# A change to a kernel

A Trainium2 kernel in raw Bass. Each change is traced through the code before it is run; then its result is given, and at the end why.

## The inputs

From the reference program:

~~~python
kernel_name = 'mk_lm_tower_d1_tok_ids512_r4_b3e938'
~~~

The reference program's inputs, by name, type and shape:

~~~text
x: int32 [32, 96]
L0_tok_emb: float32 [8000, 128]
L0_tok_Wq: float32 [128, 128]
L0_tok_bq: float32 [128]
L0_tok_Wk: float32 [128, 128]
L0_tok_bk: float32 [128]
L0_tok_Wv: float32 [128, 128]
L0_tok_bv: float32 [128]
L0_tok_attn_scale: float32 [128]
L0_tok_Wo: float32 [128, 128]
L0_tok_bo: float32 [128]
L0_tok_g1: float32 [128]
L0_tok_beta1: float32 [128]
L0_tok_W1: float32 [128, 512]
L0_tok_bf1: float32 [512]
L0_tok_W2: float32 [512, 128]
L0_tok_bf2: float32 [128]
L0_tok_g2: float32 [128]
L0_tok_beta2: float32 [128]
L0_attn_Wq: float32 [1024, 128]
L0_attn_Wk: float32 [1024, 128]
L0_attn_Wv: float32 [1024, 128]
L0_attn_Wo: float32 [128, 1024]
L0_ffn_ln1_g: float32 [128]
L0_ffn_ln1_b: float32 [128]
L0_ffn_Wr: float32 [128, 64]
L0_ffn_codebook: float32 [64, 64]
L0_ffn_W1: float32 [64, 128, 512]
L0_ffn_b1: float32 [64, 512]
L0_ffn_W2: float32 [64, 512, 128]
L0_ffn_b2: float32 [64, 128]
L0_ffn_Ws1: float32 [128, 256]
L0_ffn_bs1: float32 [256]
L0_ffn_Ws2: float32 [256, 128]
L0_ffn_bs2: float32 [128]
L0_ffn_ffln_g: float32 [128]
L0_ffn_ffln_b: float32 [128]
L0_ffn_Wf1: float32 [128, 512]
L0_ffn_bf1: float32 [512]
L0_ffn_Wf2: float32 [512, 128]
L0_ffn_bf2: float32 [128]
~~~

## The kernel

This version passes the check below. Parts that the changes do not touch are left out, as marked.

~~~python
from contextlib import ExitStack
import concourse.bass as bass
import numpy as np
from concourse import mybir
F32 = mybir.dt.float32
I32 = mybir.dt.int32
U32 = mybir.dt.uint32
ACT = mybir.ActivationFunctionType
ALU = mybir.AluOpType
AX = mybir.AxisListType
B, N, D = 32, 96, 128
G = 2
PAIRS = B // G
TN = G * N
# ... lines 15 to 17 left out
E, DR, TOPK, DSH = 64, 64, 2, 256
# ... lines 19 to 21 left out
MAXT = -(-((T * TOPK - E) // TILE + E) // RING) * RING
RESULT_LOADS = ((0, 1), (1, 2), (2, PAIRS))
TABN = E * T
# ... lines 25 to 28 left out
CPB = QM // CQ
CH = G * CPB
# ... lines 31 to 44 left out
def wait(eng, sem, value, most=None):
    if known(value):
        if most is not None:
            value = min(value, most)
        if value <= 0:
            return
    eng.wait_ge(sem, value)
# ... lines 52 to 65 left out
def at(n, k, stage, *which):
    p = n - k
    if not known(p) or 0 <= p < PAIRS:
        stage(p, *which)
def program(nc, io, out):
    with ExitStack() as ctx:
        def sb(name, shape, dt=F32):
            return ctx.enter_context(nc.sbuf_tensor(name, shape, dt))
# ... lines 74 to 83 left out
        iota_e = sb("iota_e", [128, E])
# ... lines 85 to 87 left out
        x1bT = sb("x1bT", [D, TN])
# ... lines 89 to 95 left out
        w2 = sb("w2", [D, FC, D])
        spread = sb("spread", [128, PAIRS * G * TOPK * D])
        raw = spread[:, 0:4 * H * D].rearrange("p (a n) -> p a n", a=4)
        mh = sb("mh", [D, H * D])
        vo = sb("vo", [D, H * D])
        wr = sb("wr", [D, DR])
        cbT = sb("cbT", [DR, E])
        ws1 = sb("ws1", [D, DSH])
        ws2 = sb("ws2", [D, SC2, D])
        wf1 = sb("wf1", [D, DFF])
        wf2 = sb("wf2", [D, FC, D])
        cols = sb("cols", [D, 11 + FC + SC2 + FC])
        bq, bk, ascale = cols[:, 0:1], cols[:, 1:2], cols[:, 2:3]
        ln1_g, ln1_b, ffln_g, ffln_b = (cols[:, i:i + 1] for i in range(3, 7))
        bv, g1, beta1, bf2 = (cols[:, i:i + 1] for i in range(7, 11))
        bf1 = cols[:, 11:11 + FC]
        bs1 = cols[:, 11 + FC:11 + FC + SC2]
        fbf1 = cols[:, 11 + FC + SC2:]
        apad = sb("apad", [D, 64])
        neghalf = sb("neghalf", [N, 2 * G])
        bs2q = sb("bs2q", [N, D])
        tok_i = sb("tok_i", [N, B], I32)
        tok_f = sb("tok_f", [N, B])
        neg_f = sb("neg_f", [N, B])
        eidx = sb("eidx", [N, B], I32)
        choice = sb("choice", [N, B * TOPK], I32)
        res = sb("res", [N, PAIRS, G, D])
        hall = sb("hall", [D, PAIRS, TN])
        gaps = sb("gaps", [N, PAIRS * G])
        gap_e = sb("gap_e", [N, PAIRS * G])
        wts = sb("wts", [N, PAIRS, G * TOPK])
        tid_now = sb("tid_now", [N, G * TOPK], I32)
        slot_now = sb("slot_now", [N, G * TOPK], I32)
        hm = sb("hm", [N, G, D])
# ... lines 130 to 136 stand in the diff
        p1 = sb("p1", [128, SPLIT, N])
        p1T = sb("p1T", [N, G, N])
        x1 = sb("x1", [N, G, D])
        x1h = sb("x1h", [N, G, D])
        x1T = sb("x1T", [D, TN])
        hid = sb("hid", [D, FC, TN])
        xg = sb("xg", [N, G, D])
        h0 = sb("h0", [N, G, D])
        xa = sb("xa", [N, G, D])
        xaT = sb("xaT", [D, TN])
        gT = sb("gT", [D, H, TN])
        vv = sb("vv", [N, G, H * D])
        pr_all = sb("pr", [128, G * H, N])
        pr = pr_all[0:N, :, :]
        sentinel = pr_all[:, :, :].rearrange("p a n -> p (a n)").bitcast(I32)
        prT = sb("prT", [N, G * H, N])
        mx2 = sb("mx2", [N, G * H])
        es2 = sb("es2", [N, G * H])
        rs2 = sb("rs2", [N, G * H])
        h1n = sb("h1n", [N, G, D])
        tn = sb("tn", [N, G, D])
        rT = sb("rT", [DR, TN])
        top = sb("top", [N, G, 8])
        topi = sb("topi", [N, G, 8], U32)
        topf = sb("topf", [N, G * TOPK])
        oh = sb("oh", [N, G, TOPK, E])
        ohs = sb("ohs", [N, G, E])
        cums = sb("cums", [N, G, E])
        cum = cums[:, 0, :]
        rjunk = sb("rjunk", [N, G * TOPK, E])
        rank = sb("rank", [N, G * TOPK])
        slotf = sb("slotf", [N, G * TOPK])
        stat = {n: sb("stat_" + n, [N, G, 6]) for n in ("x1", "x2", "h0", "h1")}
        mv = {n: sb("mv_" + n, [N, G, 2]) for n in ("x1", "x2", "h0", "h1")}
        rstd = {n: sb("rstd_" + n, [N, G]) for n in ("x1", "x2", "h0")}
        ve = {n: sb("ve_" + n, [N, G]) for n in ("x1", "x2", "h0")}
        ve_h = sb("ve_h", [N, 2 * G])
        rstd_h = sb("rstd_h", [N, 2 * G])
        cntf = sb("cntf", [MAXT, E])
        cnti = sb("cnti", [MAXT, E], I32)
        ntf = sb("ntf", [MAXT, E])
        tend = sb("tend", [MAXT, E])
        le = sb("le", [MAXT, E])
        lejunk = sb("lejunk", [MAXT, E])
        tcol = sb("tcol", [MAXT, 8])
        ui = sb("ui", [MAXT, 1], I32)
        tinfo = sb("tinfo", [MAXT, 4])
        ttab = sb("ttab", [1, MAXT + 3], I32)
        trow = sb("trow", [MAXT, 1], I32)
        idrows = sb("idrows", [MAXT, TILE], I32)
        idf = sb("idf", [MAXT, TILE])
        wbuf = sb("wbuf", [D, RING, WCOLS])
        b2buf = sb("b2buf", [TILE, RING, D])
        iall = sb("iall", [TILE, MAXT], I32)
        igather = sb("igather", [TILE, RING], I32)
        iscatter = sb("iscatter", [TILE, RING], I32)
        hrow = [sb(f"hrow{r}", [TILE, D]) for r in range(RING)]
        hbT = sb("hbT", [D, 2, TILE])
        act_h = sb("act_h", [D, 2, DFF])
        eo = [sb(f"eo{r}", [TILE, D]) for r in range(RING)]
        tbuf = sb("tbuf", [D, 2, CW])
        ring = [tbuf[:, 0, :], tbuf[:, 1, :], spread[:, 4 * H * D:4 * H * D + CW],
                wbuf[:, :, :].rearrange("p a n -> p (a n)")[:, 0:CW]]
        er = spread[0:N, :].rearrange("p (a g k d) -> p a g k d", a=PAIRS, g=G, k=TOPK)
        wl = sb("wl", [N, G * TOPK])
        sh = sb("sh", [D, SC2, TN])
        of = sb("of", [N, G, D])
        hm1, hm2, rh, rh2, fn, fT, fh = x1, xs, x1h, xg, xa, xT, hid
        fstat, fmv, fve, frstd = stat["x1"], mv["x1"], ve["x1"], rstd["x1"]
# ... lines 206 to 214 stand in the diff
        p_rank = p_ranks.rearrange("p (g n) -> p g n", g=G)
        p_o = b_o[0:N, 0:G * D].rearrange("p (g n) -> p g n", g=G)
        s = {n: ctx.enter_context(nc.semaphore("s_" + n)) for n in [
            "ids", "ld_a", "ld_b", "late", "consts", "gate", "pool_c", "tab_init", "setup_mm", "setup",
            "raw_mm", "raw_ev", "emb0", "emb1", "emb2", "xs", "kept", "xs_t", "xT", "qk", "qk_ev", "add", "tanh", "score",
            "nmax", "exp1", "p1t", "p1T", "vp", "vp_ev", "att", "x1", "x1h", "x1_t", "x1T", "x1bT", "f", "f_ev", "y2",
            "x2", "h0_rows", "xa", "xa_t", "xaT", "hg", "hg_ev", "hv", "hv_ev", "s2", "s2_ev", "exp2", "rs2", "pn",
            "t2", "t2_ev", "o_init", "o", "h1n", "res", "tn", "tn_t", "hT", "r", "rT", "lg", "routed", "gap",
            "oh", "rank_ps", "rank", "slot", "tid", "scat", "tn_st", "gap_e", "wts", "chain",
            *[f"{m}_{n}" for m in ("var", "rstd") for n in ("x1", "x2", "h0", "h1")],
            "cnt", "tinfo", "trow", "ttab", "idrows", "idf", "ids_t", "iall", "cg", "cs",
            *[f"{n}{r}" for n in ("w", "h", "st") for r in range(RING)],
            "tr", "hbT", "g1", "silu", "g2", "eo",
            *[f"er{i}" for i in range(len(RESULT_LOADS))], "sh_ps", "sh", "ys", "fve", "frstd", "fn", "fT_ps",
            "fT", "f1", "fa", "f2", "of", "out"]}
        s_w, s_h, s_st = ([s[f"{n}{r}"] for r in range(RING)] for n in ("w", "h", "st"))
        BANK_S = [big[1], big[0], big[2], big[0]]
        BANK_T = [big[1], big[2], big[0], big[2]]
        BANK_G = [big[0], big[1], big[2], big[0]]
        BANK_V = [big[1], big[2], big[0], big[1]]
        block = ctx.enter_context(nc.Block())
        def gate(eng, sem, value):
            eng.wait_ge(sem, value)
            eng.sem_inc(s["gate"], 1)
        def turns_less(eng, n):
            at = MAXT + n
            return eng.value_load(ttab[0:1, at:at + 1], min_val=T * TOPK // TILE // RING - n,
                                  max_val=MAXT // RING - n)
        def pair_of(t, p):
            return t[:, bass.ds(p, 1), :, :].rearrange("p a g d -> p (a g) d")
        @block.sync
        def _(sp):
            def load(dst, src, sem):
                sp.dma_start(dst, src).then_inc(sem, 16)
# ... lines 249 to 273 left out
            def store_tokens(p):
                gate(sp, s["tn"], p + 1)
                rows = tok_dram[bass.ds(p * TN * TOPK, TN * TOPK), :]
# ... lines 277 to 284 left out
            def load_tile(u, r, again=True):
# ... lines 286 to 288 left out
                e = sp.value_load(ttab[0:1, bass.ds(t, 1)], min_val=0, max_val=E - 1)
# ... lines 290 to 299 left out
            for i, (first, past) in enumerate(RESULT_LOADS):
                sp.dma_start(er[:, first:past, :, :, :].rearrange("n a g k d -> n (a g) (k d)"),
                             eo_dram[first * TN * TOPK:past * TN * TOPK, :].rearrange(
# ... lines 303 to 313 left out
        def _(pool):
# ... lines 315 to 333 left out
            pool.iota(iota_e[:, :], [[1, E]], base=0, channel_multiplier=0,
# ... lines 335 to 342 left out
                pool.tensor_copy(pair_of(res, p), xs[:, :, :]).then_inc(s["kept"], 1)
            def root(p, n):
                pool.wait_ge(s["var_" + n], p + 1)
                pool.tensor_tensor(rstd[n][:, :], ve[n][:, :], neghalf[:, 0:G], ALU.pow)\
                    .then_inc(s["rstd_" + n], 1)
            def roots_h1(p):
                pool.wait_ge(s["var_h1"], p + 1)
                pool.tensor_tensor(rstd_h[:, :], ve_h[:, :], neghalf[:, :], ALU.pow).then_inc(s["rstd_h1"], 1)
            def normalise(p, k):
                pool.wait_ge(s["rs2"], 4 * p + k + 1)
                v = pr[:, 4 * k:4 * k + 4, :]
                pool.tensor_tensor(v, v, rs2[:, 4 * k:4 * k + 4].unsqueeze(2).to_broadcast([N, 4, N]),
                                   ALU.mult).then_inc(s["pn"], 1)
            def take_ids(p):
                if known(p) and p == 0:
                    pool.wait_ge(s["tab_init"], 16)
                if not (known(p) and p == 0):
                    gate(pool, s["scat"], p * 16 * G * TOPK)
                pool.tensor_copy(tid_now[:, :], choice[:, bass.ds(p * G * TOPK, G * TOPK)]).then_inc(s["tid"], 1)
                gate(pool, s["slot"], p + 1)
                gate(pool, s["tid"], p + 1)
            def scatter_ids(p, g):
                for k in range(TOPK):
                    j = g * TOPK + k
                    pool.indirect_dma_start(
                        tab_dram, bass.IndirectOffsetOnAxis(ap=slot_now[:, j:j + 1].bitcast(U32), axis=0),
                        tid_now[:, j:j + 1], None, bounds_check=TABN - 1,
                        oob_is_err=False).then_inc(s["scat"], 16)
            def body(n):
                at(n, 2, root, "x2")
                at(n, 3, normalise, 1)
                at(n, 2, root, "h0")
                at(n, 3, normalise, 2)
                at(n, 3, normalise, 3)
# ... lines 377 to 386 stand in the diff
            pool.indirect_dma_start(
                idrows[:, :], None, tab_dram.rearrange("(a b) n -> a (b n)", b=TILE),
                bass.IndirectOffsetOnAxis(ap=trow[:, :].bitcast(U32), axis=0),
                bounds_check=TABN // TILE - 1, oob_is_err=False).then_inc(s["idrows"], 16)
            pool.wait_ge(s["ttab"], 1)
            turns = turns_less(pool, 0)
            pool.wait_ge(s["tn_st"], 16 * TOPK * PAIRS)
            def gather_tile(u, r, again=True):
                t = u * RING + r
                gate(pool, s["cg"], t + 1)
                if again:
                    gate(pool, s["tr"], t - RING + 1)
                pool.indirect_dma_start(
                    hrow[r][:, :], None, tok_dram,
                    bass.IndirectOffsetOnAxis(ap=igather[:, r:r + 1].bitcast(U32), axis=0),
                    bounds_check=TOPK * T - 1, oob_is_err=False).then_inc(s_h[r], 16)
            def scatter_tile(u, r):
                t = u * RING + r
                gate(pool, s["cs"], t + 1)
                gate(pool, s["eo"], t + 1)
                pool.indirect_dma_start(
                    eo_dram, bass.IndirectOffsetOnAxis(ap=iscatter[:, r:r + 1].bitcast(U32), axis=0),
                    eo[r][:, :], None, bounds_check=TOPK * T - 1, oob_is_err=False).then_inc(s_st[r], 16)
            for r in range(RING):
                gather_tile(0, r, again=False)
            gather_tile(1, 0)
            gather_tile(1, 1)
            gather_tile(1, 2)
            scatter_tile(0, 0)
            gather_tile(1, 3)
            scatter_tile(0, 1)
            with pool.Fori(2, turns) as u:
                gather_tile(u, 0)
# ... lines 420 to 443 left out
        def _(act):
            act.preload_act_table(ACT.Exp)
            def tanh(p, c):
                act.wait_ge(s["add"], p * CH + c + 1)
                v = ring[c % TRING]
                act.activation(v, v, ACT.Tanh).then_inc(s["tanh"], 1)
            def xT_copy(p):
                act.wait_ge(s["xs_t"], p + 1)
                act.activation(xT[:, :], b_t[:, 0:TN], ACT.Identity).then_inc(s["xT"], 1)
# ... lines 453 to 457 left out
            def x1T_affine(p):
                act.wait_ge(s["x1_t"], p + 1)
                act.activation(x1T[:, :], b_t[:, 0:TN], ACT.Identity, bias=beta1, scale=g1).then_inc(s["x1T"], 1)
                act.activation(x1bT[:, :], b_t[:, 0:TN], ACT.Identity, bias=b1f2[:, :], scale=g1)\
                    .then_inc(s["x1bT"], 1)
            def relu(p, k):
                act.wait_ge(s["f"], 2 * p + k + 1)
                for j in range(2):
                    c = 2 * k + j
                    last = act.activation(hid[:, c, :], [big[2], big[1]][k][:, j * TN:(j + 1) * TN], ACT.Relu,
                                          bias=bf1[:, c:c + 1])
                last.then_inc(s["f_ev"], 1)
            def xaT_copy(p):
                act.wait_ge(s["xa_t"], p + 1)
                act.activation(xaT[:, :], b_t[:, 0:TN], ACT.Identity).then_inc(s["xaT"], 1)
            def g_copy(p, k):
                act.wait_ge(s["hg"], 4 * p + k + 1)
                act.activation(gT[:, 2 * k:2 * k + 2, :].rearrange("p a n -> p (a n)"),
                               BANK_G[k][:, 0:2 * TN], ACT.Identity).then_inc(s["hg_ev"], 1)
# ... lines 477 to 490 left out
            def hT_affine(p):
                act.wait_ge(s["tn_t"], p + 1)
                act.activation(hall[:, bass.ds(p, 1), :].rearrange("p a n -> p (a n)"), b_t[:, 0:TN],
                               ACT.Identity, bias=ln1_b, scale=ln1_g).then_inc(s["hT"], 1)
            def rT_copy(p):
                act.wait_ge(s["r"], p + 1)
                act.activation(rT[:, :], p_rT, ACT.Identity).then_inc(s["rT"], 1)
# ... lines 498 to 575 left out
            def silu_shared(p):
                act.wait_ge(s["sh_ps"], p + 1)
                for c in range(SC2):
                    last = act.activation(sh[:, c, :], b_t[:, c * TN:(c + 1) * TN], ACT.Silu,
                                          bias=bs1[:, c:c + 1])
                last.then_inc(s["sh"], 1)
            def silu_last(p):
                for c in range(FC):
                    if c % 2 == 0:
                        act.wait_ge(s["f1"], 2 * p + c // 2 + 1)
                    act.activation(fh[:, c, :], big[c // 2][:, (c % 2) * TN:(c % 2 + 1) * TN],
                                   ACT.Silu, bias=fbf1[:, c:c + 1]).then_inc(s["fa"], 1)
            def f_affine(p):
                act.wait_ge(s["fT_ps"], p + 1)
                act.activation(fT[:, :], b_o[:, 0:TN], ACT.Identity, bias=ffln_b, scale=ffln_g)\
# ... lines 591 to 601 left out
            silu_last(PAIRS - 2)
            f_affine(PAIRS - 1)
            silu_last(PAIRS - 1)
        @block.vector
        def _(dve):
            class Chain:
                count, base, first = 0, None, 0
                def __init__(self, links):
                    self.links = links
                def link(self, ins):
                    self.count += 1
                    ins.then_inc(s["chain"], 1)
                def now(self):
                    return self.count if self.base is None else self.base + self.count
                def wait(self):
                    dve.wait_ge(s["chain"], self.now())
                def gate(self):
                    gate(dve, s["chain"], self.now())
                def enter(self, n):
                    self.start, self.first = self.count, n
                def at(self, n):
                    self.base = n * self.links + (self.start - self.first * self.links)
                    self.count = 0
                def leave(self, n):
                    assert self.count == self.links, self.count
                    self.base, self.count = None, self.start + (n - self.first) * self.links
            ch = Chain(DVE_LINKS)
            dve.wait_ge(s["ids"], 16)
            ch.link(dve.tensor_copy(tok_f[:, :], tok_i[:, :]))
            ch.wait()
            ch.link(dve.tensor_scalar(neg_f[:, :], tok_f[:, :], 0.0, float(VOCAB), ALU.is_lt, ALU.mult))
            ch.wait()
            ch.link(dve.tensor_tensor(tok_f[:, :], tok_f[:, :], neg_f[:, :], ALU.add))
            ch.wait()
# ... lines 636 to 655 stand in the diff
                    kv.unsqueeze(1).unsqueeze(1).to_broadcast([D, SPLIT * QG, CQ, N]), ALU.add)\
                    .then_inc(s["add"], 1)
            def x_rows(p):
                if known(p) and p == 0:
                    dve.wait_ge(s["emb0"], 16 * G)
                elif known(p) and p <= 2:
                    dve.wait_ge(s["emb1"], 16 * G * 2)
                else:
                    dve.wait_ge(s["emb2"], 16 * G * (PAIRS - 3))
                wait(dve, s["xs_t"], p)
                wait(dve, s["kept"], p)
                dve.scalar_tensor_tensor(xs[:, :, :], pair_of(res, p), float(np.float32(D) ** np.float32(0.5)),
                                         pe_rows[:, :].unsqueeze(1).to_broadcast([N, G, D]),
                                         ALU.mult, ALU.add).then_inc(s["xs"], 1)
            def setup(p):
                if not (known(p) and p == 0):
                    return
                dve.wait_ge(s["setup_mm"], 1)
                dve.wait_ge(s["ld_b"], 16 * (2 + len(ROWS)))
                dve.tensor_scalar(bs2q[:, :], row["bs2"][:, :], SHARED, None, ALU.mult)
                dve.tensor_copy(wvo[:, :], big[0][:, 0:D])
                ch.link(dve.tensor_tensor(v_bias[:, :], big[0][0:N, D:2 * D], row["bo"][:, :], ALU.add))
                gate(dve, s["chain"], ch.now())
                dve.sem_inc(s["setup"], 1)
            def products(p):
                if not (known(p) and p == 0):
                    return
                for i in range(4):
                    dve.wait_ge(s["raw_mm"], i + 1)
                    bank = [big[0], big[1], big[2], b_o][i]
                    dst = (mh if i < 2 else vo)[:, (i % 2) * 512:(i % 2 + 1) * 512]
                    if i < 2:
                        dve.tensor_scalar(dst, bank[:, :], -SCALE, None, ALU.mult).then_inc(s["raw_ev"], 1)
                    else:
                        dve.tensor_copy(dst, bank[:, :]).then_inc(s["raw_ev"], 1)
            def v_rows(p):
                dve.wait_ge(s["vp"], p + 1)
                wait(dve, s["att"], p)
                dve.tensor_tensor(vrow[:, :, 0:D], p_vp, v_bias[:, :].unsqueeze(1).to_broadcast([N, G, D]),
                                  ALU.add).then_inc(s["vp_ev"], 1)
            def softmax1_max(p):
                dve.wait_ge(s["score"], CH * (p + 1))
# ... lines 698 to 719 left out
            def x1_rows(p):
# ... lines 721 to 724 left out
                for g in range(G):
                    last = dve.scalar_tensor_tensor(x1[:, g, :], p_att[:, g, 0:D], rsum[:, g:g + 1],
                                                    pair_of(res, p)[:, g, :], ALU.mult, ALU.add)
                last.then_inc(s["x1"], 1)
                dve.wait_ge(s["x1"], p + 1)
                variance(p, "x1", x1)
            def x1_norm(p):
                dve.wait_ge(s["rstd_x1"], p + 1)
                for g in range(G):
                    last = dve.tensor_scalar(x1h[:, g, :], x1[:, g, :], mv["x1"][:, g, 0:1], rstd["x1"][:, g:g + 1],
                                             ALU.subtract, ALU.mult)
                last.then_inc(s["x1h"], 1)
            def x2_rows(p):
                dve.wait_ge(s["y2"], p + 1)
                variance(p, "x2", p_y)
                for g in range(G):
                    last = dve.scalar_tensor_tensor(xg[:, g, :], p_y[:, g, :], mv["x2"][:, g, 0:1],
                                                    row["g2"][:, :], ALU.subtract, ALU.mult)
                last.then_inc(s["x2"], 1)
            def x2_norm(p):
                dve.wait_ge(s["rstd_x2"], p + 1)
                dve.wait_ge(s["x2"], p + 1)
                wait(dve, s["o_init"], p)
                for g in range(G):
                    last = dve.scalar_tensor_tensor(h0[:, g, :], xg[:, g, :], rstd["x2"][:, g:g + 1],
# ... lines 750 to 772 left out
            def h1_stats(p):
# ... lines 774 to 788 left out
            def route(p):
                gate(dve, s["lg"], p + 1)
                for g in range(G):
                    last = dve.max(top[:, g, :], p_lg[:, g, :])
                ch.link(last)
                ch.gate()
                for g in range(G):
                    last = dve.max_index(topi[:, g, :], top[:, g, :], p_lg[:, g, :])
# ... lines 797 to 799 left out
            def one_hot(p):
# ... lines 801 to 803 left out
                ch.link(dve.tensor_tensor(
                    oh[:, :, :, :].rearrange("p g k e -> p (g k) e"),
                    iota_e[0:N, :].unsqueeze(1).to_broadcast([N, G * TOPK, E]),
                    topf[:, :].unsqueeze(2).to_broadcast([N, G * TOPK, E]), ALU.is_equal))
# ... lines 808 to 811 left out
            def ranks(p):
                gate(dve, s["rank_ps"], p + 1)
                for g in range(G):
                    for k in range(TOPK):
                        j = g * TOPK + k
                        last = dve.tensor_tensor_reduce(rjunk[:, j, :], p_rank[:, g, :], oh[:, g, k, :], 1.0, 0.0,
                                                        ALU.mult, ALU.add, rank[:, j:j + 1])
                last.then_inc(s["rank"], 1)
                dve.tensor_tensor(cums[:, 0, :], cums[:, 1, :], ohs[:, 1, :], ALU.add)
                dve.wait_ge(s["rank"], p + 1)
                ch.link(dve.scalar_tensor_tensor(slotf[:, :], topf[:, :], float(T), rank[:, :], ALU.mult, ALU.add))
                wait(dve, s["scat"], p * 16 * G * TOPK)
                ch.wait()
                dve.tensor_scalar(slot_now[:, :], slotf[:, :], 1.0, None, ALU.mult).then_inc(s["slot"], 1)
            def body(n):
                at(n, 0, add, 2)
                at(n, 1, softmax1_max)
                at(n, 2, x2_rows)
                at(n, 3, mask_max, 3)
                at(n, 3, inv_sums, 1)
                at(n, 0, add, 3)
                at(n, 1, p1T_copy)
                at(n, 2, x2_norm)
                at(n, 3, inv_sums, 2)
                at(n, 0, add, 4)
                at(n, 0, setup)
                at(n, 2, xa_norm)
                at(n, 3, inv_sums, 3)
                at(n, 4, route)
                at(n, 0, add, 5)
                at(n, -1, x_rows)
                at(n, 1, x1_rows)
                at(n, 4, one_hot)
                at(n, 0, add, 6)
                at(n, 1, x1_norm)
# ... lines 847 to 857 stand in the diff
                at(n, 3, h1_norm)
                at(n, 2, mask_max, 2)
            in_turns(dve, body, ch)
            dve.wait_ge(s["cnt"], 1)
            ch.link(dve.tensor_scalar(cnti[:, :], b_t[0:MAXT, 0:E], float(TILE - 1), None, ALU.add))
            ch.wait()
            ch.link(dve.tensor_scalar(cnti[:, :], cnti[:, :], TILE.bit_length() - 1, None, ALU.logical_shift_right))
            ch.wait()
            ch.link(dve.tensor_copy(ntf[:, :], cnti[:, :]))
            ch.link(dve.memset(cntf[:, :], 1.0))
            ch.wait()
            ch.link(dve.tensor_tensor_scan(tend[:, :], cntf[:, :], ntf[:, :], 0.0, ALU.mult, ALU.add))
            ch.wait()
            ch.link(dve.tensor_scalar(le[:, :], tend[:, :], iota_t[0:MAXT, 0:1], None, ALU.is_le))
            ch.wait()
            ch.link(dve.tensor_reduce(tcol[:, 0:1], le[:, :], AX.X, ALU.add))
            ch.link(dve.tensor_tensor_reduce(lejunk[:, :], le[:, :], ntf[:, :], 1.0, 0.0, ALU.mult, ALU.add,
                                             tcol[:, 1:2]))
            ch.wait()
            ch.link(dve.tensor_scalar(tinfo[:, 0:1], tcol[:, 0:1], float(E - 1), None, ALU.min))
            ch.link(dve.tensor_tensor(tcol[:, 2:3], iota_t[0:MAXT, 0:1], tcol[:, 1:2], ALU.subtract))
            ch.link(dve.tensor_scalar(ui[:, :], tend[:, E - 1:E], float(RING - 1), 1.0 / RING, ALU.add, ALU.mult))
            ch.wait()
            ch.link(dve.scalar_tensor_tensor(tcol[:, 3:4], tinfo[:, 0:1], float(T // TILE), tcol[:, 2:3],
                                             ALU.mult, ALU.add))
            ch.wait()
            dve.tensor_scalar(trow[:, :], tcol[:, 3:4], float(TABN // TILE - 1), None, ALU.min)
            ch.link(dve.tensor_copy(tcol[:, 5:6], ui[:, :]))
            ch.wait()
            ch.link(dve.scalar_tensor_tensor(tcol[:, 6:7], tcol[:, 5:6], float(-RING), tend[:, E - 1:E],
                                             ALU.mult, ALU.add))
            ch.wait()
            ch.link(dve.tensor_scalar(tcol[:, 7:8], tcol[:, 6:7], float(-RING), None, ALU.is_le))
            ch.wait()
# ... lines 892 to 896 left out
            dve.tensor_copy(ttab[0:1, :], b_y[0:1, 0:MAXT + 3]).then_inc(s["ttab"], 1)
# ... lines 898 to 915 left out
            def eo_copy(u, r):
# ... lines 917 to 920 left out
                dve.tensor_tensor(eo[r][:, :], [b_s, b_qk][r % 2][:, 0:D], b2buf[:, r, :], ALU.add)\
# ... lines 922 to 975 left out
            def output(p):
# ... lines 977 to 980 left out
                for g in range(G):
                    last = dve.tensor_tensor(of[:, g, :], [b_s, b_qk][g][0:N, 0:D], rh[:, g, :], ALU.add)
# ... lines 983 to 990 left out
            keep_rh(1)
            ch2.enter(2)
            with dve.Fori(2, PAIRS - 1) as p:
                ch2.at(p)
                mixture(p)
                output(p - 1)
                keep_rh(p)
            ch2.leave(PAIRS - 1)
            mixture(PAIRS - 1)
            output(PAIRS - 2)
            keep_rh(PAIRS - 1)
            output(PAIRS - 1)
        @block.tensor
        def _(pe):
            pe.wait_ge(s["ld_a"], 16 * 5)
            def score(p, c):
                if c == 0:
                    if known(p) and p == 0:
                        pe.wait_ge(s["consts"], 1)
                    wait(pe, s["exp1"], p)
                pe.wait_ge(s["tanh"], p * CH + c + 1)
                g, cc = c // CPB, c % CPB
                t = ring[c % TRING].rearrange("p (s a m n) -> p s a m n", s=SPLIT, a=QG, m=CQ)
                for m in range(CQ):
                    line = QM * g + CQ * cc + m
                    for a in range(QG):
                        last = pe.matmul(b_s[32 * a:32 * a + 32, 0:SPLIT * N], apad[:, 31 - line:63 - line],
                                         t[:, :, a, m, :], start=(line == 0), stop=(line == G * QM - 1))
                last.then_inc(s["score"], 1)
            def xs_turn(p):
                pe.wait_ge(s["xs"], p + 1)
                for g in range(G):
                    last = pe.transpose(b_t[:, g * N:(g + 1) * N], xs[:, g, :], ident[0:N, 0:N])
# ... lines 1024 to 1030 stand in the diff
            def setup(p):
                if not (known(p) and p == 0):
                    return
                pe.wait_ge(s["ld_b"], 16 * (2 + len(ROWS)))
                pe.matmul(big[0][:, 0:D], wvT[:, :], wo[:, :], start=True, stop=True)
                pe.matmul(big[0][0:N, D:2 * D], bv_all[:, :], wo[:, :], start=True, stop=True)\
                    .then_inc(s["setup_mm"], 1)
            def v_rows(p):
# ... lines 1039 to 1045 stand in the diff
            def products(p):
                if not (known(p) and p == 0):
                    return
                pe.wait_ge(s["late"], 16 * 14)
                pe.wait_ge(s["vp_ev"], 1)
                for i in range(4):
                    bank = [big[0], big[1], big[2], b_o][i]
                    for j in range(4):
                        h = (i % 2) * 4 + j
                        a, b = (1, 0) if i < 2 else (2, 3)
                        last = pe.matmul(bank[:, j * D:(j + 1) * D], raw[:, a, h * D:(h + 1) * D],
                                         raw[:, b, h * D:(h + 1) * D], start=True, stop=True)
                    last.then_inc(s["raw_mm"], 1)
            def p1_turn(p):
                pe.wait_ge(s["exp1"], p + 1)
                wait(pe, s["hT"], p - 2)
                for x in range(SPLIT):
                    last = pe.transpose(b_t[0:N, x * 128:(x + 1) * 128], p1[:, x, :], ident[:, :])
                last.then_inc(s["p1t"], 1)
            def attend1(p):
                pe.wait_ge(s["p1T"], p + 1)
                pe.wait_ge(s["vp_ev"], p + 1)
                wait(pe, s["x2"], p)
                for g in range(G):
                    last = pe.matmul(p_att[:, g, :], p1T[:, g, :], vrow[:, g, :], start=True, stop=True)
                last.then_inc(s["att"], 1)
            def x1_turn(p):
                pe.wait_ge(s["x1h"], p + 1)
                wait(pe, s["xT"], p + 3, PAIRS)
                for g in range(G):
                    last = pe.transpose(b_t[:, g * N:(g + 1) * N], x1h[:, g, :], ident[0:N, 0:N])
                last.then_inc(s["x1_t"], 1)
            def ffn1(p, k):
                if k == 0:
                    pe.wait_ge(s["x1T"], p + 1)
                    if known(p) and p == 0:
                        pe.wait_ge(s["raw_ev"], 4)
                    wait(pe, s["hv_ev"], 4 * p - 2)
                else:
                    wait(pe, s["s2_ev"], 4 * p - 3)
                for j in range(2):
                    c = 2 * k + j
                    last = pe.matmul([big[2], big[1]][k][:, j * TN:(j + 1) * TN], w1[:, c * D:(c + 1) * D],
                                     x1T[:, :], start=True, stop=True)
                last.then_inc(s["f"], 1)
# ... lines 1091 to 1096 stand in the diff
                    pe.matmul(p_y[:, g, :], x1bT[:, g * N:(g + 1) * N], ident[:, :], start=True, stop=False)
                    for c in range(FC):
                        last = pe.matmul(p_y[:, g, :], hid[:, c, g * N:(g + 1) * N], w2[:, c, :],
                                         start=False, stop=(c == FC - 1))
                last.then_inc(s["y2"], 1)
            def xa_turn(p):
                pe.wait_ge(s["xa"], p + 1)
                for g in range(G):
                    last = pe.transpose(b_t[:, g * N:(g + 1) * N], xa[:, g, :], ident[0:N, 0:N])
                last.then_inc(s["xa_t"], 1)
            def heads_g(p, k):
                if k == 0:
                    pe.wait_ge(s["xaT"], p + 1)
                    wait(pe, s["t2_ev"], 4 * p - 1)
                elif k == 1:
                    wait(pe, s["hv_ev"], 4 * p)
                elif k == 2:
                    wait(pe, s["t2_ev"], 4 * p)
                else:
                    pe.wait_ge(s["hg_ev"], 4 * p + 1)
                for j in range(2):
                    h = 2 * k + j
                    last = pe.matmul(BANK_G[k][:, j * TN:(j + 1) * TN], mh[:, h * D:(h + 1) * D],
                                     xaT[:, :], start=True, stop=True)
                last.then_inc(s["hg"], 1)
            def heads_v(p, k):
                if k < 3:
                    pe.wait_ge(s["hg_ev"], 4 * p + 2 + k)
                else:
                    pe.wait_ge(s["t2_ev"], 4 * p + 1)
                g = k // 2
                pe.matmul(BANK_V[k][0:N, :], xaT[:, g * N:(g + 1) * N],
                          vo[:, (k % 2) * 512:(k % 2 + 1) * 512], start=True, stop=True).then_inc(s["hv"], 1)
            def scores(p, k):
# ... lines 1131 to 1137 left out
                else:
                    pe.wait_ge(s["s2_ev"], 4 * p + 2)
                g = k // 2
                h = (k % 2) * 4
                pe.matmul(BANK_S[k][0:N, 0:4 * N], xaT[:, g * N:(g + 1) * N], gT[:, h:h + 4, g * N:(g + 1) * N],
                          start=True, stop=True).then_inc(s["s2"], 1)
            def pr_turn(p, k):
                if k == 0:
                    wait(pe, s["f_ev"], 2 * p + 4, 2 * PAIRS)
                else:
                    pe.wait_ge(s["s2_ev"], [0, 4 * p + 3, 4 * p + 4, 4 * p + 4][k])
                    if k == 3:
                        pe.wait_ge(s["t2_ev"], 4 * p + 2)
                pe.wait_ge(s["pn"], 4 * p + k + 1)
                for j in range(4):
                    last = pe.transpose(BANK_T[k][0:N, j * N:(j + 1) * N], pr[:, 4 * k + j, :], ident[0:N, 0:N])
                last.then_inc(s["t2"], 1)
            def o_begin(p):
                wait(pe, s["res"], p)
                pe.matmul(b_o[0:N, 0:G * D], ident[0:N, 0:N], h0[:, :, :].rearrange("p g d -> p (g d)"),
                          start=True, stop=False).then_inc(s["o_init"], 1)
            def attend2(p, k):
                pe.wait_ge(s["t2_ev"], 4 * p + k + 1)
                pe.wait_ge(s["hv_ev"], 4 * p + k + 1)
                g = k // 2
                for h in range((k % 2) * 4, (k % 2) * 4 + 4):
                    last = pe.matmul(p_o[:, g, :], prT[:, g * H + h, :], vv[:, g, h * D:(h + 1) * D],
                                     start=False, stop=(k == 3 and h == H - 1))
                if k == 3:
                    last.then_inc(s["o"], 1)
            def tn_turn(p):
                pe.wait_ge(s["tn"], p + 1)
                for g in range(G):
                    last = pe.transpose(b_t[:, g * N:(g + 1) * N], tn[:, g, :], ident[0:N, 0:N])
# ... lines 1172 to 1178 stand in the diff
                pe.wait_ge(s["rT"], p + 1)
                for g in range(G):
                    last = pe.matmul(p_lg[:, g, :], rT[:, g * N:(g + 1) * N], cbT[:, :], start=True, stop=True)
# ... lines 1182 to 1188 stand in the diff
            def body(n):
                at(n, 3, scores, 3)
                at(n, 3, pr_turn, 0)
                at(n, 3, o_begin)
                at(n, 4, tn_turn)
                at(n, 0, score, 0)
                at(n, 1, p1_turn)
                at(n, 3, pr_turn, 1)
# ... lines 1197 to 1231 stand in the diff
                at(n, 2, scores, 2)
                at(n, 1, ffn2)
                at(n, 0, score, 7)
            in_turns(pe, body)
            pe.wait_ge(s["slot"], PAIRS)
            pe.matmul(b_t[0:MAXT, 0:E], ones[:, 0:MAXT], cum, start=True, stop=True).then_inc(s["cnt"], 1)
            pe.wait_ge(s["tinfo"], 1)
            pe.matmul(b_y[0:1, 0:MAXT], tinfo[:, 0:1], ident[0:MAXT, 0:MAXT], start=True, stop=True)
            for i in range(3):
                last = pe.matmul(b_y[0:1, MAXT + i:MAXT + i + 1], tinfo[:, 1 + i:2 + i],
                                 ident[0:MAXT, 0:1], start=True, stop=True)
            last.then_inc(s["trow"], 1)
            pe.wait_ge(s["idf"], 1)
            pe.transpose(b_o[:, 0:MAXT], idf[:, :], ident[0:MAXT, 0:MAXT]).then_inc(s["ids_t"], 1)
            pe.wait_ge(s["ttab"], 1)
            turns = turns_less(pe, 0)
            def tile_turn(u, r):
                t = u * RING + r
                if not (isinstance(t, int) and t == 0):
                    pe.wait_ge(s["hbT"], t)
                pe.wait_ge(s_h[r], 16 * (u + 1))
                pe.transpose(b_t[:, 0:TILE], hrow[r][:, :], ident[:, :]).then_inc(s["tr"], 1)
            def expert1(u, r):
                t = u * RING + r
                pe.wait_ge(s["hbT"], t + 1)
                pe.wait_ge(s_w[r], 32 * (u + 1))
                for c in range(FC):
                    last = pe.matmul(big[r % 2][:, c * TILE:(c + 1) * TILE], wbuf[:, r, c * D:(c + 1) * D],
                                     hbT[:, r % 2, :], start=True, stop=True)
                last.then_inc(s["g1"], 1)
            def expert2(u, r, before):
                t = u * RING + r
                pe.wait_ge(s["silu"], t + 1)
                if r:
# ... lines 1266 to 1269 left out
                o = [b_s, b_qk][r % 2][:, 0:D]
# ... lines 1271 to 1292 left out
            def shared1(p):
                if not (isinstance(p, int) and p == 0):
                    pe.wait_ge(s["sh"], p)
                for c in range(SC2):
                    last = pe.matmul(b_t[:, c * TN:(c + 1) * TN], ws1[:, c * D:(c + 1) * D],
# ... lines 1298 to 1314 left out
            def last1(p):
# ... lines 1316 to 1318 left out
                for c in range(FC):
                    last = pe.matmul(big[c // 2][:, (c % 2) * TN:(c % 2 + 1) * TN], wf1[:, c * D:(c + 1) * D],
# ... lines 1321 to 1323 left out
            def last2(p):
                if not (isinstance(p, int) and p == 0):
                    pe.wait_ge(s["of"], p)
                for c in range(FC):
                    pe.wait_ge(s["fa"], FC * p + c + 1)
                    for g in range(G):
                        last = pe.matmul([b_s, b_qk][g][0:N, 0:D], fh[:, c, g * N:(g + 1) * N], wf2[:, c, :],
# ... lines 1331 to 1351 left out
def _inputs(inputs):
# ... lines 1353 to 1371 left out
    w2 = f["L0_ffn_W2"].reshape(E, FC, D, D).transpose(0, 2, 1, 3).reshape(E, D, DFF)
    b1 = f["L0_ffn_b1"].reshape(E, FC, D).transpose(0, 2, 1)
# ... lines 1374 to 1395 left out
~~~

## The check

Each version is built for the chip and then run in the instruction-level simulator with its race detector on. The run must end, and the outputs must be finite and agree with the reference within bounds. A version can fail by a data race, a semaphore race, a deadlock, NaN or inf, wrong values, a read of memory that it has not written, or a refusal by the build. The simulator fills memory that was never written with NaN and refuses most reads of bytes that still belong to an earlier tile.

## Change 1, to the kernel above

~~~diff
--- before.py
+++ after.py
@@ -130,7 +130,7 @@
         xs = sb("xs", [N, G, D])
         xT = sb("xT", [D, TN])
         qT = sb("qT", [D, TN])
-        kT = sb("kT", [D, TN])
+        bqk = sb("bqk", [D, 1])
         vrow = sb("vrow", [N, G, VC])
         nmax = sb("nmax", [128, SPLIT])
         rsum = sb("rsum", [N, G])
@@ -206,9 +206,10 @@
         b_s, b_qk, b_o, b_t, b_y = ps("b_s"), ps("b_qk"), ps("b_o"), ps("b_t"), ps("b_y")
         big = [ps("big0"), ps("big1"), ps("big2")]
         p_score = b_s[:, 0:SPLIT * N].rearrange("p (s n) -> p s n", s=SPLIT)
-        p_vp = b_qk[0:N, 0:G * D].rearrange("p (g n) -> p g n", g=G)
-        p_rT = b_qk[0:DR, 0:TN]
-        p_lg = b_qk[0:N, 256:256 + G * E].rearrange("p (g e) -> p g e", g=G)
+        p_k = b_qk[:, TN:2 * TN]
+        p_vp = b_y[0:N, 0:G * D].rearrange("p (g n) -> p g n", g=G)
+        p_rT = b_y[0:DR, 0:TN]
+        p_lg = b_y[0:N, 288:288 + G * E].rearrange("p (g e) -> p g e", g=G)
         p_att = b_y[0:N, 0:G * VC].rearrange("p (g n) -> p g n", g=G)
         p_y = b_y[0:N, 0:G * D].rearrange("p (g n) -> p g n", g=G)
         p_ranks = b_y[0:N, 320:320 + G * E]
@@ -377,10 +378,10 @@
                 at(n, 5, scatter_ids, 1)
                 at(n, 1, root, "x1")
                 at(n, -1, keep_x)
+                at(n, 3, roots_h1)
+                at(n, 2, normalise, 0)
                 at(n, 4, take_ids)
                 at(n, 4, scatter_ids, 0)
-                at(n, 3, roots_h1)
-                at(n, 2, normalise, 0)
             in_turns(pool, body)
             pool.wait_ge(s["scat"], 16 * TOPK * B)
             pool.wait_ge(s["tinfo"], 1)
@@ -636,20 +637,20 @@
             dve.tensor_scalar(eidx[:, :], tok_f[:, :], 0.0, float(VOCAB - 1), ALU.max, ALU.min).then_inc(s["ids"], 1)
             dve.wait_ge(s["ld_a"], 16 * 5)
             dve.tensor_scalar(bv_all[:, :], ident[:, 0:N], 0.0, bv, ALU.mult, ALU.add)
+            dve.tensor_tensor(bqk[:, :], bq, bk, ALU.add)
             dve.tensor_tensor(b1f2[:, :], beta1, bf2, ALU.add)
             dve.wait_ge(s["pool_c"], 4)
             dve.tensor_copy(apad[:, 31:32], ascale).then_inc(s["consts"], 1)
             def qk_evac(p):
                 dve.wait_ge(s["qk"], p + 1)
                 wait(dve, s["add"], p * CH)
-                dve.tensor_scalar(qT[:, :], b_qk[:, 0:TN], bq, None, ALU.add)
-                dve.tensor_scalar(kT[:, :], b_qk[:, TN:2 * TN], bk, None, ALU.add).then_inc(s["qk_ev"], 1)
+                dve.tensor_scalar(qT[:, :], b_qk[:, 0:TN], bqk[:, :], None, ALU.add).then_inc(s["qk_ev"], 1)
                 dve.wait_ge(s["qk_ev"], p + 1)
             def add(p, c):
                 wait(dve, s["score"], p * CH + c - TRING + 1)
                 g, cc = c // CPB, c % CPB
                 qv = qT[:, g * N:(g + 1) * N].rearrange("p (x m) -> p x m", m=QM)[:, :, CQ * cc:CQ * cc + CQ]
-                kv = kT[:, g * N:(g + 1) * N]
+                kv = p_k[:, g * N:(g + 1) * N]
                 dve.tensor_tensor(
                     ring[c % TRING].rearrange("p (x m n) -> p x m n", m=CQ, n=N),
                     qv.unsqueeze(3).to_broadcast([D, SPLIT * QG, CQ, N]),
@@ -847,11 +848,11 @@
                 at(n, 0, v_rows)
                 at(n, 0, add, 7)
                 at(n, 2, mask_max, 0)
-                at(n, 4, ranks)
+                at(n, 0, products)
+                at(n, 3, h1_stats)
                 at(n, -1, qk_evac)
                 at(n, -1, add, 0)
-                at(n, 0, products)
-                at(n, 3, h1_stats)
+                at(n, 4, ranks)
                 at(n, 2, mask_max, 1)
                 at(n, -1, add, 1)
                 at(n, 2, inv_sums, 0)
@@ -1024,7 +1025,7 @@
                 last.then_inc(s["xs_t"], 1)
             def qk(p):
                 pe.wait_ge(s["xT"], p + 1)
-                wait(pe, s["vp_ev"], p)
+                wait(pe, s["add"], p * CH)
                 for i in range(2):
                     last = pe.matmul(b_qk[:, i * TN:(i + 1) * TN], wqk[:, i, :], xT[:, :], start=True, stop=True)
                 last.then_inc(s["qk"], 1)
@@ -1039,7 +1040,7 @@
                 if known(p) and p == 0:
                     pe.wait_ge(s["setup"], 1)
                 wait(pe, s["routed"], p - 3)
-                wait(pe, s["qk_ev"], p + 1)
+                wait(pe, s["x1"], p)
                 for g in range(G):
                     last = pe.matmul(p_vp[:, g, :], xT[:, g * N:(g + 1) * N], wvo[:, :], start=True, stop=True)
                 last.then_inc(s["vp"], 1)
@@ -1091,6 +1092,7 @@
             def ffn2(p):
                 pe.wait_ge(s["x1"], p + 1)
                 wait(pe, s["rank"], p - 2)
+                wait(pe, s["vp_ev"], p + 2, PAIRS)
                 pe.wait_ge(s["x1bT"], p + 1)
                 pe.wait_ge(s["f_ev"], 2 * p + 2)
                 for g in range(G):
@@ -1172,7 +1174,7 @@
                 last.then_inc(s["tn_t"], 1)
             def router(p):
                 pe.wait_ge(s["hT"], p + 1)
-                wait(pe, s["qk_ev"], p + 5, PAIRS)
+                wait(pe, s["x2"], p + 3, PAIRS)
                 pe.matmul(p_rT, wr[:, :], hall[:, bass.ds(p, 1), :].rearrange("p a n -> p (a n)"),
                           start=True, stop=True).then_inc(s["r"], 1)
             def logits(p):
@@ -1182,7 +1184,7 @@
                 last.then_inc(s["lg"], 1)
             def ranks(p):
                 pe.wait_ge(s["oh"], p + 1)
-                wait(pe, s["x1"], p + 4, PAIRS)
+                wait(pe, s["vp_ev"], p + 5, PAIRS)
                 pe.matmul(p_ranks, tri[:, :], ohs[:, :, :].rearrange("p g e -> p (g e)"), start=True, stop=False)
                 pe.matmul(p_ranks, ones[:, 0:N], cums[:, :, :].rearrange("p g e -> p (g e)"),
                           start=False, stop=True).then_inc(s["rank_ps"], 1)
@@ -1197,35 +1199,35 @@
                 at(n, 4, router)
                 at(n, 0, setup)
                 at(n, 0, score, 1)
+                at(n, 4, logits)
                 at(n, 1, attend1)
                 at(n, 3, pr_turn, 2)
                 at(n, 3, heads_v, 3)
                 at(n, 3, attend2, 0)
                 at(n, 2, xa_turn)
-                at(n, 4, logits)
                 at(n, 0, score, 2)
                 at(n, 3, pr_turn, 3)
                 at(n, 2, heads_g, 0)
                 at(n, 2, heads_g, 1)
                 at(n, 3, attend2, 1)
-                at(n, 0, v_rows)
                 at(n, 0, score, 3)
                 at(n, -1, xs_turn)
                 at(n, 2, heads_g, 2)
                 at(n, 2, heads_g, 3)
                 at(n, 2, heads_v, 0)
                 at(n, 3, attend2, 2)
-                at(n, 4, ranks)
+                at(n, 0, v_rows)
                 at(n, 1, x1_turn)
                 at(n, 0, score, 4)
                 at(n, 2, heads_v, 1)
                 at(n, 2, heads_v, 2)
                 at(n, 2, scores, 0)
-                at(n, -1, qk)
+                at(n, 4, ranks)
                 at(n, 3, attend2, 3)
                 at(n, 1, ffn1, 0)
                 at(n, 0, products)
                 at(n, 0, score, 5)
+                at(n, -1, qk)
                 at(n, 2, scores, 1)
                 at(n, 1, ffn1, 1)
                 at(n, 0, score, 6)
~~~

### Trace

**1. The hunks in order.**
- SBUF: `kT` goes and `bqk` [D,1] comes.
- PSUM views: `p_k` is b_qk columns 192:384. `p_vp`, `p_rT` and `p_lg` move from b_qk to b_y; `p_lg` sits at 288:416.
- Pool: `roots_h1` and `normalise 0` move ahead of `take_ids` and `scatter_ids 0`.
- DVE setup: writes `bqk`. `qk_evac` evacuates only q, with bias `bqk`. `add` reads `p_k` in place.
- DVE body: `products` and `h1_stats` precede `qk_evac`; `ranks` follows `add 0`.
- PE waits:
  - `qk` waits on `add` instead of `vp_ev`.
  - `v_rows` waits on `x1` instead of `qk_ev`.
  - `ffn2` also waits on `vp_ev`.
  - `router` waits on `x2`.
  - `ranks` waits on `vp_ev`.
- PE body: `logits` moves before `attend1`; `v_rows` moves after `attend2 2`; `ranks` and `qk` move later.

**2. Does the bias survive?** Before, the sum was (q+bq)+(k+bk). Now it is (q+bq+bk)+k. The values agree up to rounding. `bqk` is a [D,1] fp32 pointer scalar from SBUF and the q tensor is fp32 in PSUM, which is legal.

**3. Who writes `bqk` before its first read?** The write `dve.tensor_tensor(bqk[:, :], bq, bk, ALU.add)` carries no increment. `qk_evac(0)` waits `qk` ≥ 1, which follows `xT`, then `xs_t`, then `xs` from `x_rows(0)`, a DVE instruction issued after the `bqk` write. ScalarE and VectorE queues are stated to be strict FIFO, and an increment fires on completion, so the read is several semaphores behind the write.

**4. `add` with a PSUM operand.** `qv` is SBUF and `kv` is PSUM. The Trainium skill's PSUM page allows a VectorE instruction at most one tensor input from PSUM, and here there is exactly one. `p_k` is written by `qk`, and DVE waited on `qk` ≥ p+1 in `qk_evac`.

**5. Is b_qk overwritten under an add?** `qk(p)` waits `add` ≥ 8p (CH taken as 8, since scores and adds run 0 to 7), so all adds of pair p−1 are complete. In body n, `qk(n+1)` needs `add(n,7)`, which needs `score` ≥ 8n+4 (TRING taken as 4). PE issues `qk` after `score 5`, at count 8n+6. DVE reaches `add 7` after `v_rows(n)`, which PE issues earlier than `qk`. No cycle here. After the move no other printed loop instruction writes b_qk.

**6. The other DVE moves.** `h1_stats(n-3)` presumably needs `o` from `attend2 3`, which PE issues before `qk`; its body is left out. `products` at n = 0 needs `raw_mm`, and PE `products` also comes before `qk`. DVE `ranks(n-4)` needs `rank_ps`, issued by PE before `qk` as well. Pool `roots_h1` then waits `var_h1`, ahead of `slot`, and `normalise 0` waits `rs2`, which DVE gives after `ranks`. DVE `ranks` waits only for scatters of earlier pairs, which Pool issued already. These close.

**7. Which PE instructions share b_y now?** In the new body n the PE order of b_y writers is: `router(n-4)`, `logits(n-4)`, `attend1(n-1)`, `v_rows(n)`, `ranks(n-4)`, `ffn2(n-1)`. The readers and their signals are:
- `rT_copy` (ACT) gives `rT`.
- `route` (DVE) presumably gives `routed`, its increment being left out.
- `x1_rows` gives `x1`.
- `v_rows` on DVE gives `vp_ev`.
- DVE `ranks` gives `rank`.
- `x2_rows` gives `x2`.

The PSUM page says two engines on one bank and quadrant collide even at disjoint columns, so each writer must wait for the reader before it.

**8. Each handover, middle trip n = 10.**
- `ffn2(8)` of body 9 to `router(6)`: `x2` ≥ 9, so pair 8 is read. Closed.
- `router(6)` to `logits(6)`: `pe.wait_ge(s["rT"], p + 1)`. Closed.
- `attend1(9)` to `v_rows(10)`: `x1` ≥ 10, pair 9 read; and `routed` ≥ 7, pair 6 read. Closed.
- `v_rows(10)` to `ranks(6)`: `vp_ev` ≥ 11. Closed.
- `ranks(6)` to `ffn2(9)`: `rank` ≥ 7 and `vp_ev` ≥ 11. Closed.
- `logits(6)` to `attend1(9)`: taken next.

**9. Does `attend1` wait for `route`?** Its waits are `pe.wait_ge(s["p1T"], p + 1)`, `pe.wait_ge(s["vp_ev"], p + 1)` and `wait(pe, s["x2"], p)`. With p = 9 these are `p1T` ≥ 10, `vp_ev` ≥ 10 and `x2` ≥ 9. In the DVE body, `x2_rows(8)` and `p1T_copy(9)` both stand before `at(n, 4, route)`, with `x2_norm`, `inv_sums 2`, `xa_norm`, `inv_sums 3` and one add between. `vp_ev` ≥ 10 comes from body 9. None of the three therefore implies that `route(6)` has run. PE's only `routed` wait is in `v_rows`, further down its queue.

So after `logits(6)` PE may go straight on to `matmul(p_att[:, g, :], ...)` in b_y, partitions 0:96, while DVE runs `dve.max(top..., p_lg[:, g, :])` and `max_index` on b_y columns 288:416, same partitions. In fact `route` cannot start until `lg`, raised by the instruction just ahead of `attend1`, and `attend1`'s own conditions are normally already met.

**10. Did the old order avoid it?** Before, `p_lg` lay in b_qk and `attend1` wrote b_y, and `logits` came after `attend1`, so the pair shared no bank. The next b_qk writer was `v_rows`, which waits on `routed`. The old `ranks` waited on `x1`, although its columns 320:448 lie past `p_att`, so guarding was by bank. Only the move of `p_lg` exposes the gap.

**11. Could values be hurt instead?** Whether `p_att` reaches column 288 depends on VC, which is left out; starting at 288 suggests the columns are disjoint. `start=True` clears written-bits and not data, and no group is open in b_y at that point. Values would survive; the bank access is what stays unordered.

**12. First occurrence.** `logits(0)` and `attend1(3)` meet at n = 4, then every turn to n = PAIRS, where `attend1(15)` follows `logits(12)`.

**13. Remaining deadlock question.** `logits` now blocks PE until ACT's `rT_copy`, ahead of `attend1`, `heads_v 3` and `xa_turn`. The ACT body order is left out, so whether `rT_copy` sits behind work needing those cannot be settled.

**14. Weighing.** The unordered PE write and DVE read of bank b_y is present on every schedule from n = 4. A deadlock through ACT order is possible but unsupported by printed lines. The forecast is a race report on b_y between `attend1` and `route`.

Verdict before the run: it fails with a data race (chance of passing: 12 in 100).

### Result

The version failed with a data race.

~~~text
RaceCondition: Single-core race (core 0)
WRITE(xT) without proper synchronization with prior op READ(xT) which is PE instruction #57, but this WRITE is only synchronized with PE instructions through #56.
Prior Instruction I-3645 :  PE Matmult wait:S[s_setup]>=1 out=[dt.float32@b_y_set:[[512, 96], [1, 128]]] in=[dt.float32@wvo_set:[[128, 128], [1, 128]], dt.float32@xT_set:[[192, 128], [1, 96]]] start_tensor_calc=True stop_tensor_calc=True tile_size=(128, 128) tile_position=(0, 0) 
Current Instruction I-1071 : ACT Activation wait:S[s_xs_t]>=2 out=[dt.float32@xT_set:[[192, 128], [1, 192]]] in=[dt.float32@b_t_set:[[512, 128], [1, 192]], 0, 1, 0] func=ActivationFunctionType.Identity  update:S[s_xT]++1
~~~

## Trying a fix

The prior read is the first matmul of `v_rows(0)` (PE #57, `s_setup` >= 1), reading `xT`. The current write is `xT_copy(1)`, whose `xs_t` >= 2 covers PE only through #56. The change puts `at(n, 0, v_rows)` below `at(n, -1, xs_turn)`, so `xs_turn(n+1)` releases the overwrite of pair n's `xT` too early. `v_rows` must precede `xs_turn`; DVE issues the `x1_rows` it awaits directly after `x_rows`, which `xs_turn` awaits anyway. A wait in `xT_copy` would lean on ACT's left-out order.

The same slip, a moved reader unguarded, is step 9's: `attend1` needs `routed` >= p - 2. Placing `logits` and `attend1` after `xa_turn` keeps that new wait behind the earlier PE work, and spares step 13's early stall on `rT`.

~~~diff
--- before.py
+++ after.py
@@ -1068,4 +1068,5 @@
                 pe.wait_ge(s["vp_ev"], p + 1)
                 wait(pe, s["x2"], p)
+                wait(pe, s["routed"], p - 2)
                 for g in range(G):
                     last = pe.matmul(p_att[:, g, :], p1T[:, g, :], vrow[:, g, :], start=True, stop=True)
@@ -1200,10 +1201,10 @@
                 at(n, 0, setup)
                 at(n, 0, score, 1)
-                at(n, 4, logits)
-                at(n, 1, attend1)
                 at(n, 3, pr_turn, 2)
                 at(n, 3, heads_v, 3)
                 at(n, 3, attend2, 0)
                 at(n, 2, xa_turn)
+                at(n, 4, logits)
+                at(n, 1, attend1)
                 at(n, 0, score, 2)
                 at(n, 3, pr_turn, 3)
@@ -1212,4 +1213,5 @@
                 at(n, 3, attend2, 1)
                 at(n, 0, score, 3)
+                at(n, 0, v_rows)
                 at(n, -1, xs_turn)
                 at(n, 2, heads_g, 2)
@@ -1217,5 +1219,4 @@
                 at(n, 2, heads_v, 0)
                 at(n, 3, attend2, 2)
-                at(n, 0, v_rows)
                 at(n, 1, x1_turn)
                 at(n, 0, score, 4)
~~~

PE order now makes `xs_t` follow `v_rows`, so `xT_copy` is ordered after the read. The b_y sequence stays router, logits, attend1, v_rows, ranks, ffn2, each behind its reader. At turn n, `attend1(n-1)` awaits count n-3, exactly `route(n-4)`, and DVE reaches it from earlier PE work. The main risk is a stall or a further race in the left-out ACT order or `x1_rows` waits, which the early stop at pair 0 could hide. Chance of passing: 73 in 100.

The patched version passed the check.

The pass bears out that an `xs_t` raised behind the `v_rows` reads protects them; the patched version was not run on a chip. That "`v_rows` must precede `xs_turn`" is too strict: a wait in `xT_copy` for the `v_rows` matmuls would also order the write, if ACT's left-out order allows it. It cures that fault and gives up the place of `v_rows` behind `xs_turn` and the earlier one of `logits`; it also moves `attend1` behind `xa_turn`. Step 9's gap is not "The same slip, a moved reader unguarded": the reader `route` kept its place, and `p_lg` and `logits` were moved. The `routed` wait is sound by bank but was not tested alone. That the old place of `logits` "spares step 13's early stall" is a guess at left-out ACT lines.

## Why change 1 failed

The deciding rule, from the code and the Trainium skill's TensorE page (matmuls complete in program order), is that an increment on a matmul or transpose covers, on PE's queue, its own instruction and the matmuls and transposes ahead of it, and nothing behind it. Before the change `v_rows` stood ahead of `xs_turn`, so `xs_t` also covered its `xT` reads. A chip has no more order here: a pair's value rows could be computed from the next pair's `xT`.

The trace in hindsight. The trace foresaw the outcome by a wrong cause: it blamed `attend1` against `route` on b_y. Step 1 noted that `v_rows` moves after `attend2 2`, but no step asked what the `xs_turn` it passes releases.

Step 10 is false: "Only the move of `p_lg` exposes the gap". Putting `logits` ahead of `attend1` is needed too: behind it, the next b_y writer would be `v_rows`, which waits on `routed`.

Step 11 is false for a chip where it says "Values would survive": by the Trainium skill's PSUM page, a read that collides with another engine's access mostly returns wrong data, at disjoint columns of the bank too.

The b_y fault of steps 9 and 12 follows from the code from n = 4, but the failing run stopped earlier, so no run showed it. The patched version keeps `p_lg` in b_y and `logits` first, and closes the gap with the `routed` wait in `attend1`. Steps 6 and 13 rested on left-out lines. The patched version puts `logits` back behind `xa_turn`, so its pass does not settle step 13's doubt about ACT order.

To carry over. When a stage is moved past another on the same queue, list the buffers it reads and find who overwrites them; if only an increment of the stage that was passed ordered the overwriter behind those reads, the move has taken their protection away.
